# A change to a kernel

A Trainium2 kernel in Tile for eight cores. Each change is traced through the code before it is run; then its result is given, and at the end why.

## The inputs

From the reference program:

~~~python
kernel_name = 'mk_adj_ffn_d1_adj_r2_e0c368'
~~~

The reference program's inputs, by name, type and shape, before any split over the cores:

~~~text
x: bfloat16 [128, 64, 128]
adj: bfloat16 [64, 64]
L0_gnn_W1: bfloat16 [256, 128]
L0_gnn_b1: bfloat16 [256]
L0_gnn_g1: bfloat16 [256]
L0_gnn_be1: bfloat16 [256]
L0_gnn_W2: bfloat16 [128, 256]
L0_gnn_b2: bfloat16 [128]
L0_gnn_g2: bfloat16 [128]
L0_gnn_be2: bfloat16 [128]
L0_ffn_router_w: bfloat16 [8, 128]
L0_ffn_w1: bfloat16 [8, 341, 128]
L0_ffn_w2: bfloat16 [8, 128, 341]
L0_ffn_w3: bfloat16 [8, 341, 128]
~~~

## The kernel

This version passes the check below.

~~~python
import concourse.bass as bass
import concourse.tile as tile
from concourse import mybir
from concourse.libnrt import PhysicalAddress, fabric_of
from concourse.replica_groups import get_dma_mask_from_physical, logical_to_physical_core_id
BF = mybir.dt.bfloat16
F32 = mybir.dt.float32
AF = mybir.ActivationFunctionType
ALU = mybir.AluOpType
AX = mybir.AxisListType
ET = mybir.EngineType
EPS = 1e-5
TOK = 1024
NT = 8
E, H, C = 8, 341, 128
T, Q = 11, 31
NG = 2
KP = 124
NCH = NG * T
def input_shard_spec():
    return {"x": (("core_a", "core_b", "hbm"), None, None)}
def kernel(tc, ins, outs):
    nc = tc.nc
    with (
        tc.sbuf_pool(name="const", bufs=1) as cp,
        tc.sbuf_pool(name="act", bufs=4) as wp,
        tc.psum_pool(name="ps", bufs=1) as pp,
        tc.manual_schedule(engines={ET.PE, ET.Activation, ET.DVE, ET.Pool, ET.SP}),
    ):
        body(tc, nc, ins, outs[0], cp, wp, pp)
def body(tc, nc, ins, out, cp, wp, pp):
    V, S, G, PE = nc.vector, nc.scalar, nc.gpsimd, nc.tensor
    group = [list(range(8))]
    def sb(shape, dt, name, pool=cp, **kw):
        return pool.tile(shape, dt, name=name, **kw)
    def psum(name, tag, dt):
        return pp.tile([128, 512 if dt is F32 else 1024], dt, name=name, tag=tag, bufs={"g": 6, "w": 1, "d": 1}[tag])
    def psg(name, dt=F32):
        return psum(name, "g", dt)
    def psw(name, dt=F32):
        return psum(name, "w", dt)
    def psd(name, dt=F32):
        return psum(name, "d", dt)
    x_tok = sb([128, NT, C], BF, "x_tok")
    a2 = sb([128, 64], BF, "a2")
    xr = ins["x"].rearrange("b n c -> (b n) c").rearrange("(t p) c -> p t c", p=128)
    w1n = sb([128, 2, 128], BF, "w1n")
    w2n = sb([128, 256], BF, "w2n")
    rwn = sb([8, 128], BF, "rwn")
    bn = sb([128, 6], BF, "bn")
    nat = {nm: sb([KP, NG, T * C], BF, nm + "nat") for nm in ("w1", "w3")}
    nat["w2"] = sb([C, E, H], BF, "w2nat")
    for t in (0, 2):
        nc.sync.dma_start(out=x_tok[:, t:t + 2, :], in_=xr[:, t:t + 2, :])
    for b in range(2):
        nc.sync.dma_start(out=a2[64 * b:64 * b + 64, :], in_=ins["adj"][:, :])
    for t in (4, 6):
        nc.sync.dma_start(out=x_tok[:, t:t + 2, :], in_=xr[:, t:t + 2, :])
    nc.sync.dma_start(out=w1n[:], in_=ins["L0_gnn_W1"].rearrange("(j p) c -> p j c", p=128))
    nc.sync.dma_start(out=w2n[:], in_=ins["L0_gnn_W2"][:, :])
    nc.sync.dma_start(out=rwn[:], in_=ins["L0_ffn_router_w"][:, :])
    for nm in ("w1", "w3"):
        nc.sync.dma_start(
            out=nat[nm][:],
            in_=ins["L0_ffn_" + nm].rearrange("e h c -> (e h c)").rearrange("(g p f) -> p g f", g=NG, p=KP))
    nc.sync.dma_start(out=nat["w2"][:], in_=ins["L0_ffn_w2"].rearrange("e c h -> c e h"))
    rank = nc.sync.partition_id()
    epsc = sb([128, 1], F32, "epsc")
    V.memset(epsc[:], EPS)
    warm = sb([128, 1], F32, "warm")
    S.activation(warm[:], epsc[:], AF.Sqrt)
    ones_f = sb([128, 128], F32, "ones_f")
    id_f = sb([128, 128], F32, "id_f")
    a32 = sb([128, 128], F32, "a32")
    mhalf = sb([128, 4], F32, "mhalf")
    V.memset(mhalf[:], -0.5)
    G.memset(ones_f[:], 1.0)
    G.affine_select(out=id_f[:], in_=ones_f[:], compare_op=ALU.is_equal, fill=0.0, base=0,
                    pattern=[[-1, 128]], channel_multiplier=1)
    G.memset(a32[:], 0.0)
    G.dma_start(out=bn[:, 0:2], in_=ins["L0_gnn_g1"].rearrange("(j p) -> p j", p=128))
    G.dma_start(out=bn[:, 2:4], in_=ins["L0_gnn_be1"].rearrange("(j p) -> p j", p=128))
    jmat = sb([128, 1], BF, "jmat")
    V.memset(jmat[:], 1.0 / C)
    ident = sb([128, 128], BF, "ident")
    V.tensor_copy(ident[:], id_f[:])
    offd = sb([128, 128], F32, "offd")
    V.tensor_scalar(offd[:], id_f[:], -1.0, 1.0, ALU.mult, ALU.add)
    cmat = sb([128, 128], BF, "cmat")
    V.tensor_scalar(cmat[:], id_f[:], -1.0 / C, None, ALU.add)
    def keep_warm(ps, n):
        for _ in range(n):
            PE.matmul(ps[:, 0:128], lhsT=ident[:], rhs=ident[:], start=True, stop=True)
    idle0 = psd("idle0")
    keep_warm(idle0, 28)
    for b in (slice(0, 64), slice(64, 128)):
        G.tensor_tensor(a32[b, b], a2[b, :], id_f[b, b], ALU.add)
    dg = psg("dg")
    PE.matmul(dg[:, 0:1], lhsT=a32[:], rhs=ones_f[:, 0:1], start=True, stop=True)
    st = sb([128, NT, 6], F32, "st")
    mv = sb([128, NT, 2], F32, "mv")
    rstd = sb([128, NT], F32, "rstd")
    nmr = sb([128, NT], F32, "nmr")
    xh = sb([128, NT, C], BF, "xh")
    def ln_stats(t):
        V.bn_stats(st[:, t, :], x_tok[:, t, :])
    def ln_aggr(t):
        V.bn_aggr(mv[:, t, :], st[:, t, :])
    def ln_sqrt(hf):
        sl = slice(4 * hf, 4 * hf + 4)
        S.activation(rstd[:, sl], mv[:, sl, 1], AF.Sqrt, bias=epsc[:, 0:1], scale=1.0)
    def ln_rec(hf):
        sl = slice(4 * hf, 4 * hf + 4)
        V.reciprocal(rstd[:, sl], rstd[:, sl])
        V.scalar_tensor_tensor(nmr[:, sl], mv[:, sl, 0], -1.0, rstd[:, sl], ALU.mult, ALU.mult)
    def ln_apply(t, eng):
        if eng is S:
            S.activation(xh[:, t, :], x_tok[:, t, :], AF.Identity, bias=nmr[:, t:t + 1], scale=rstd[:, t:t + 1])
        else:
            eng.tensor_scalar(xh[:, t, :], x_tok[:, t, :], mv[:, t, 0:1], rstd[:, t:t + 1], ALU.subtract, ALU.mult)
    junk = sb([128, 128], F32, "junk")
    rsum = sb([128, 1], F32, "rsum")
    dinv = sb([128, 1], F32, "dinv")
    ahs = sb([128, 128], F32, "ahs")
    ahT = sb([128, 128], BF, "ahT")
    for t in range(4):
        ln_stats(t)
    for t in range(4):
        ln_aggr(t)
    ln_sqrt(0)
    V.scalar_tensor_tensor(junk[:], a32[:], 1.0, offd[:], ALU.mult, ALU.mult, accum_out=rsum[:])
    S.activation(dinv[:], dg[:, 0:1], AF.Sqrt, bias=rsum[:, 0:1], scale=1.0)
    ln_stats(4)
    ln_rec(0)
    V.reciprocal(dinv[:], dinv[:])
    ln_apply(1, G)
    ln_apply(2, S)
    ln_apply(3, S)
    V.tensor_scalar(ahs[:], a32[:], dinv[:, 0:1], None, ALU.mult)
    ln_apply(0, V)
    ln_stats(5)
    ahT_ps = psw("ahT_ps")
    wt_ps = psg("wt_ps", BF)
    xT_ps = psd("xT_ps", BF)
    for t in range(4):
        PE.transpose(xT_ps[:, t * 128:(t + 1) * 128], x_tok[:, t, :], ident[:])
    for j in range(2):
        PE.transpose(wt_ps[:, j * 128:(j + 1) * 128], w1n[:, j, :], ident[:])
    for j in range(2):
        PE.transpose(wt_ps[:, 256 + j * 128:256 + (j + 1) * 128], w2n[:, j * 128:(j + 1) * 128], ident[:])
    PE.transpose(wt_ps[:, 512:520], rwn[:], ident[0:8, 0:8])
    PE.transpose(ahT_ps[:, 0:128], ahs[:], id_f[:])
    for t in range(4, 8):
        PE.transpose(xT_ps[:, t * 128:(t + 1) * 128], x_tok[:, t, :], ident[:])
    keep_warm(psg("idle1"), 5)
    V.tensor_scalar(ahT[:], ahT_ps[:, 0:128], dinv[:, 0:1], None, ALU.mult)
    ln_stats(6)
    ln_stats(7)
    for t in range(4, 8):
        ln_aggr(t)
    ln_sqrt(1)
    w12T = sb([128, 520], BF, "w12T")
    S.copy(w12T[:], wt_ps[:, 0:520])
    ln_rec(1)
    ln_apply(4, G)
    for t in range(5, 8):
        ln_apply(t, V)
    G.dma_start(out=bn[:, 4:5], in_=ins["L0_gnn_g2"].rearrange("(j p) -> p j", p=128))
    G.dma_start(out=bn[:, 5:6], in_=ins["L0_gnn_be2"].rearrange("(j p) -> p j", p=128))
    aggT = sb([128, TOK], BF, "aggT")
    h_ps = [[None, None], [None, None]]
    st1 = sb([128, 2, 2, 6], F32, "st1")
    for nh in range(2):
        sl = slice(nh * 512, (nh + 1) * 512)
        ag = psg(f"ag{nh}")
        for t in range(4):
            PE.matmul(ag[:, t * 128:(t + 1) * 128], lhsT=xh[:, nh * 4 + t, :], rhs=ahT[:], start=True, stop=True)
        S.copy(aggT[:, sl], ag[:])
        for j in range(2):
            p = psg(f"h{j}{nh}")
            PE.matmul(p[:], lhsT=w12T[:, j * 128:(j + 1) * 128], rhs=aggT[:, sl], start=True, stop=True)
            V.bn_stats(st1[:, j, nh, :], p[:])
            h_ps[j][nh] = p
    xT = sb([128, 2, 512], BF, "xT")
    def reorder(eng, dst, src, **kw):
        d = dst.rearrange("c (a b p) -> c a p b", a=2, b=2)
        s = src.rearrange("c (a p b) -> c a p b", a=2, b=2)
        if kw:
            eng.activation(d, s, AF.Identity, **kw)
        else:
            eng.copy(d, s)
    wT = {"w1": sb([128, NCH, KP], BF, "w1T"), "w3": sb([128, NCH, KP], BF, "w3T"), "w2": sb([KP, NCH, C], BF, "w2T")}
    def wtrans(nm, j0, ps):
        n = min(8, NCH - j0)
        w, rows = (C, KP) if nm == "w2" else (KP, 128)
        for i in range(n):
            g, t = divmod(j0 + i, T)
            if nm == "w2":
                PE.transpose(ps[0:KP, i * w:(i + 1) * w], w2p[:, j0 + i, :, :].rearrange("c e q -> c (e q)"), ident[:])
            else:
                PE.transpose(ps[:, i * w:(i + 1) * w], nat[nm][:, g, t * C:(t + 1) * C], ident[0:KP, 0:KP])
        def evac(eng, a=0, b=n):
            d = wT[nm][:, j0 + a:j0 + b, :].rearrange("p a b -> p (a b)")
            (S.copy if eng is S else V.tensor_copy)(d, ps[0:rows, a * w:b * w])
        return evac
    def exchange(src, n, name):
        rcv = sb([128, 8, n], F32, name)
        with tc.collective(replica_groups=group, shared_outs=[rcv[:]], sems=1, stream=name) as cc:
            inc = cc.remote_dma_broadcast_einops(rcv[:], src, remote_sem=cc.sems[0], repeat="R p f -> S p R f")
            cc.wait_inc(cc.sems[0], inc, acquire=[rcv[:]])
        return rcv
    for hf in range(2):
        reorder(S, xT[:, hf, :], xT_ps[:, hf * 512:(hf + 1) * 512])
    rwc_ps = psw("rwc_ps")
    PE.matmul(rwc_ps[:, 0:8], lhsT=cmat[:], rhs=w12T[:, 512:520], start=True, stop=True)
    rwf = sb([128, 8], F32, "rwf")
    rwb = sb([128, 2, 8], BF, "rwb")
    r1 = exchange(st1[:].rearrange("p a b c -> p (a b c)"), 24, "bn1")
    V.tensor_copy(rwf[:], rwc_ps[:, 0:8])
    sel = sb([32, 32, Q], BF, "sel")
    G.tensor_copy(sel[:], id_f[0:32, 0:32].unsqueeze(2).to_broadcast([32, 32, Q]))
    wtrans("w1", 0, psg("tp0", BF))(S)
    ev = wtrans("w1", 16, psd("tp2", BF))
    ev1 = wtrans("w1", 8, psw("tp1", BF))
    ev1(S)
    ev(V)
    ev3 = [wtrans("w3", 0, psd("tp3", BF)), wtrans("w3", 16, psg("tp5", BF)), wtrans("w3", 8, psw("tp4", BF))]
    keep_warm(psg("idle3"), 8)
    V.tensor_copy(rwb[:, 0, :], rwf[:])
    bnf = sb([128, 6], F32, "bnf")
    V.tensor_copy(bnf[:], bn[:])
    V.tensor_tensor(rwb[:, 1, :], rwf[:], rwb[:, 0, :], ALU.subtract)
    w2p = sb([C, NCH, 4, Q], BF, "w2p")
    for g in range(NG):
        G.tensor_copy(w2p[:, g * T:(g + 1) * T, :, :],
                      nat["w2"][:, 4 * g:4 * g + 4, :].rearrange("c e (q t) -> c t e q", t=T))
    mv1 = sb([128, 2, 2], F32, "mv1")
    s1 = sb([128, 2], F32, "s1")
    nm1 = sb([128, 1], F32, "nm1")
    sh1 = sb([128, 1], F32, "sh1")
    nsh1 = sb([128, 1], F32, "nsh1")
    for j in range(2):
        V.bn_aggr(mv1[:, j, :], r1[:, :, 12 * j:12 * j + 12])
    S.activation(s1[:], mv1[:, :, 1], AF.Sqrt, bias=epsc[:, 0:1], scale=1.0)
    V.tensor_scalar(nm1[:], mv1[:, 0, 0:1], -1.0, None, ALU.mult)
    V.reciprocal(s1[:], s1[:])
    V.tensor_tensor(s1[:], s1[:], bnf[:, 0:2], ALU.mult)
    V.scalar_tensor_tensor(nsh1[:], mv1[:, 1, 0:1], s1[:, 1:2], bnf[:, 3:4], ALU.mult, ALU.subtract)
    S.activation(sh1[:], nm1[:], AF.Identity, bias=bnf[:, 2:3], scale=s1[:, 0:1])
    u = sb([128, 2, TOK], BF, "u")
    for nh in range(2):
        sl = slice(nh * 512, (nh + 1) * 512)
        S.activation(u[:, 0, sl], h_ps[0][nh][:], AF.Relu, bias=sh1[:, 0:1], scale=s1[:, 0:1])
        V.tensor_scalar(u[:, 1, sl], h_ps[1][nh][:], s1[:, 1:2], nsh1[:, 0:1], ALU.mult, ALU.max)
    ob = sb([128, 2, 512], BF, "ob")
    st2 = sb([128, 2, 6], F32, "st2")
    mvl = sb([128, 2], F32, "mvl")
    nml = sb([128, 1], F32, "nml")
    o_ps = []
    for nh in range(2):
        p = psg(f"o{nh}")
        for j in range(2):
            PE.matmul(p[:], lhsT=w12T[:, 256 + j * 128:256 + (j + 1) * 128],
                      rhs=u[:, j, nh * 512:(nh + 1) * 512], start=(j == 0), stop=(j == 1))
        V.bn_stats(st2[:, nh, :], p[:])
        o_ps.append(p)
    r2 = exchange(st2[:].rearrange("p a b -> p (a b)"), 12, "bn2")
    ev3[2](S)
    ev3[0](S)
    xc = []
    for hf in range(2):
        p = psg(f"xc{hf}")
        PE.matmul(p[:], lhsT=cmat[:], rhs=xT[:, hf, :], start=True, stop=False)
        xc.append(p)
    lg = psd("lg")
    def logits(src, w, start):
        for i in range(8):
            for k in range(2):
                PE.matmul(lg[:, i * 8:(i + 1) * 8], lhsT=src[:, i // 4, (i % 4) * 128:(i % 4 + 1) * 128],
                          rhs=w[:, k, :], start=start and i == 0 and k == 0, stop=False, skip_group_check=True)
    logits(xT, rwb, True)
    V.bn_aggr(mvl[:], st2[:].rearrange("p a b -> p (a b)"))
    V.tensor_scalar(nml[:], mvl[:, 0:1], -1.0, None, ALU.mult)
    reorder(S, ob[:, 0, :], o_ps[0][:], bias=nml[:, 0:1], scale=1.0)
    ev3[1](V)
    mv2 = sb([128, 2], F32, "mv2")
    s2 = sb([128, 1], F32, "s2")
    dm = sb([128, 1], F32, "dm")
    t2 = sb([128, 1], F32, "t2")
    t2b = sb([128, 1], BF, "t2b")
    cms = sb([128, 128], BF, "cms")
    ct2 = sb([128, 1], F32, "ct2")
    rsf = sb([128, 8], F32, "rsf")
    rsb = sb([128, 2, 8], BF, "rsb")
    V.bn_aggr(mv2[:], r2[:].rearrange("p a b -> p (a b)"))
    S.activation(s2[:], mv2[:, 1:2], AF.Sqrt, bias=epsc[:, 0:1], scale=1.0)
    reorder(S, ob[:, 1, :], o_ps[1][:], bias=nml[:, 0:1], scale=1.0)
    V.tensor_tensor(dm[:], mvl[:, 0:1], mv2[:, 0:1], ALU.subtract)
    V.reciprocal(s2[:], s2[:])
    V.tensor_tensor(s2[:], s2[:], bnf[:, 4:5], ALU.mult)
    V.tensor_scalar(cms[:], cmat[:], s2[:, 0:1], None, ALU.mult)
    V.scalar_tensor_tensor(t2b[:], dm[:], s2[:, 0:1], bnf[:, 5:6], ALU.mult, ALU.add)
    G.tensor_scalar(rsf[:], rwf[:], s2[:, 0:1], None, ALU.mult)
    G.tensor_copy(rsb[:, 0, :], rsf[:])
    G.tensor_tensor(rsb[:, 1, :], rsf[:], rsb[:, 0, :], ALU.subtract)
    V.scalar_tensor_tensor(t2[:], dm[:], s2[:, 0:1], bnf[:, 5:6], ALU.mult, ALU.add)
    ct_ps = psg("ct_ps")
    ev2 = wtrans("w2", 0, psg("tpw20", BF))
    idle2 = psw("idle2")
    keep_warm(idle2, 6)
    PE.matmul(xc[0][:], lhsT=cms[:], rhs=ob[:, 0, :], start=False, stop=True)
    PE.matmul(ct_ps[:, 0:1], lhsT=cmat[:], rhs=t2b[:], start=True, stop=True)
    PE.matmul(xc[1][:], lhsT=cms[:], rhs=ob[:, 1, :], start=False, stop=True)
    V.tensor_copy(ct2[:], ct_ps[:, 0:1])
    ev2(V, 0, 4)
    logits(ob, rsb, False)
    PE.matmul(lg[:, 0:64].rearrange("p (t e) -> p t e", e=8), lhsT=t2b[:, 0:1].to_broadcast([128, 128]),
              rhs=rwb[:, 0:1, :].to_broadcast([128, 8, 8]), start=False, stop=True, skip_group_check=True)
    keep_warm(idle2, 8)
    sq = [sb([128, 512], BF, f"sq{hf}") for hf in range(2)]
    xcs = [sb([128, 512], F32, f"xcs{hf}") for hf in range(2)]
    rs = sb([128, 4], F32, "rs")
    rr = sb([128, 8], F32, "rr")
    rb = sb([128, 8], BF, "rb")
    xhT = sb([128, 2, 512], BF, "xhT")
    vr = [None, None]
    rB = [None, None]
    def ln2_var(hf):
        vr[hf] = psg("vr0") if hf == 0 else psw("vr1")
        for t in range(4):
            PE.matmul(vr[hf][:, t:t + 1], lhsT=sq[hf][:, t * 128:(t + 1) * 128], rhs=jmat[:], start=True, stop=True)
    def ln2_bcast(hf):
        rB[hf] = psg("rB0") if hf == 0 else psw("rB1")
        for t in range(4):
            PE.matmul(rB[hf][:, t * 128:(t + 1) * 128], lhsT=rb[:, 4 * hf + t:4 * hf + t + 1].to_broadcast([128, 128]),
                      rhs=ident[:], start=True, stop=True)
    def ln2_out(hf):
        V.tensor_tensor(xhT[:, hf, :], rB[hf][:], xcs[hf][:], ALU.mult)
    dd, m8, d, th, den, ex, mk, em, em2 = ([sb([128, 4, 8], F32, f"{n}{h}") for h in range(2)]
                                       for n in ("dd", "m8", "d", "th", "den", "ex", "mk", "em", "em2"))
    gt = [sb([128, 4, 8], BF, f"gt{h}") for h in range(2)]
    s12 = [sb([128, 4, 1], F32, f"s12{h}") for h in range(2)]
    gtT = [sb([32, 128], BF, f"gtT{h}") for h in range(2)]
    gB = sb([KP, 2, NG, 512], BF, "gB")
    bc = lambda a: a.to_broadcast([128, 4, 8])
    def gates_max(h):
        l = lg[:, 32 * h:32 * h + 32].rearrange("p (t e) -> p t e", e=8)
        for t in range(4):
            V.max(m8[h][:, t, :], l[:, t, :])
        V.tensor_tensor(dd[h][:], l, bc(m8[h][:, :, 0:1]), ALU.subtract)
    def gates_mask(h):
        l = lg[:, 32 * h:32 * h + 32].rearrange("p (t e) -> p t e", e=8)
        V.tensor_tensor(mk[h][:], l, bc(m8[h][:, :, 1:2]), ALU.is_ge)
    def gates_a(h):
        V.tensor_tensor(d[h][:], dd[h][:], bc(rr[:, 4 * h:4 * h + 4].unsqueeze(2)), ALU.mult)
        S.activation(th[h][:], d[h][:], AF.Tanh, bias=zb[:, 0:1], scale=0.5)
    def gates_b(h):
        V.tensor_scalar(den[h][:], th[h][:], -1.0, 1.0, ALU.mult, ALU.add)
        V.reciprocal(den[h][:], den[h][:])
        V.scalar_tensor_tensor(ex[h][:], th[h][:], 1.0, den[h][:], ALU.add, ALU.mult)
        V.scalar_tensor_tensor(em2[h][:], mk[h][:], 1e-9, ex[h][:], ALU.add, ALU.mult)
        V.tensor_tensor(em[h][:], ex[h][:], mk[h][:], ALU.mult)
        V.tensor_reduce(s12[h][:, :, 0], em2[h][:], AX.X, ALU.add)
        V.reciprocal(s12[h][:], s12[h][:])
        V.tensor_tensor(gt[h][:], em[h][:], bc(s12[h][:]), ALU.mult)
    def gates_t(h):
        tp = psw(f"gtT_ps{h}", BF)
        PE.transpose(tp[0:32, 0:128], gt[h][:].rearrange("p t e -> p (t e)"), ident[:])
        V.tensor_copy(gtT[h][:], tp[0:32, 0:128])
    def gates_c(h, g, eng):
        gp = psg(f"gp{h}{g}")
        for t in range(4):
            k = t * 8 + 4 * g
            PE.matmul(gp[0:KP, t * 128:(t + 1) * 128], lhsT=sel[:, k:k + 4, :].rearrange("p a b -> p (a b)"),
                      rhs=gtT[h][:], start=True, stop=True)
        (S.copy if eng is S else V.tensor_copy)(gB[:, h, g, :], gp[0:KP, :])
        return gp
    zb = sb([128, 1], F32, "zb")
    vs = sb([128, 4], F32, "vs")
    x1T = sb([128, 2, 512], BF, "x1T")
    def resid(hf):
        G.tensor_scalar(x1T[:, hf, :], ob[:, hf, :], s2[:, 0:1], t2[:, 0:1], ALU.mult, ALU.add)
        G.tensor_tensor(x1T[:, hf, :], x1T[:, hf, :], xT[:, hf, :], ALU.add)
    y = {}
    vv, hg = {}, {}
    seq = [(hf, j) for hf in range(2) for j in range(NCH)]
    NB = 14
    def up(hf, j, copy):
        p1 = psg(f"p1_{hf}_{j}")
        PE.matmul(p1[0:KP, :], lhsT=wT["w1"][:, j, :], rhs=xhT[:, hf, :], start=True, stop=True)
        p3 = psg(f"p3_{hf}_{j}")
        PE.matmul(p3[0:KP, :], lhsT=wT["w3"][:, j, :], rhs=xhT[:, hf, :], start=True, stop=True)
        s = sb([KP, 512], BF, "s", wp, bufs=6)
        h3 = sb([KP, 512], BF, "h3", wp, bufs=6) if copy else p3
        v = sb([KP, 512], BF, "v", wp, bufs=NB)
        def act():
            S.activation(s[:], p1[0:KP, :], AF.Silu)
            if copy:
                S.copy(h3[:], p3[0:KP, :])
        def fin(c=slice(0, 512)):
            V.tensor_tensor(v[:, c], h3[0:KP, c], s[:, c], ALU.mult)
            vv[hf, j] = v
        return act, fin
    def gate(i, c=slice(0, 512)):
        hf, j = seq[i]
        if c.start == 0:
            hg[hf, j] = sb([KP, 512], BF, "hgt", wp, bufs=NCH + 4)
        eng = V if i % 5 in (1, 3) or i == 0 or i >= 2 * NCH - 3 else G
        eng.tensor_tensor(hg[hf, j][:, c], gB[:, hf, j // T, c], vv[hf, j][:, c], ALU.mult)
    ybank = lambda hf, t: (y[hf][t // 2 if hf else 0], (t % 2 if hf else t) * 128)
    def down(hf, j, t):
        b, o = ybank(hf, t)
        PE.matmul(b[:, o:o + 128], lhsT=hg[hf, j][:, t * 128:(t + 1) * 128], rhs=wT["w2"][:, j, :],
                  start=(j == 0 and o == 0), stop=False, skip_group_check=True)
    def down_x(hf, t):
        b, o = ybank(hf, t)
        PE.matmul(b[:, o:o + 128], lhsT=x1T[:, hf, t * 128:(t + 1) * 128], rhs=ident[:],
                  start=False, stop=True, skip_group_check=True)
    yo = [sb([128, 512], BF, f"yo{hf}") for hf in range(2)]
    gath = sb([128, 8, 2, 512], BF, "gath")
    rank0 = lambda arm: arm.logical - arm.logical % 8
    orow = out.rearrange("b n c -> (b n) c").rearrange("(r h a p b) c -> h a p r (b c)", r=8, h=2, a=2, b=2)
    def evac(hf, a0, a1):
        S.copy(yo[hf][:, a0 * 256:a1 * 256], y[hf][a0][:, 0:(a1 - a0) * 256])
    def send(cc, pieces):
        for arm in tc.SwitchCoreId([ET.Pool], n=128):
            r = arm.logical % 8
            dst = PhysicalAddress.from_phys(logical_to_physical_core_id(rank0(arm)))
            for k, hf, a0, a1 in pieces:
                cs = slice(a0 * 256, a1 * 256)
                g = gath[:, :, hf, cs]
                if r == 0:
                    if k == 0:
                        cc.wait_entry_barrier(synchronizes=[gath[:]])
                    cc.wait_inc(cc.sems[k], sum(
                        get_dma_mask_from_physical(logical_to_physical_core_id(arm.logical + q),
                                                   arm.pa.phys).bit_count() for q in range(1, 8)), acquire=[g])
                else:
                    cc.remote_dma(g[:, r, :], yo[hf][:, cs], remote_sem=cc.sems[k], pid=dst.pnc, routing_id=dst.rid,
                                  dma_engine_mask=get_dma_mask_from_physical(arm.pa.phys, dst.phys))
        pairs = [(hf, a, slice(a * 256, (a + 1) * 256)) for _, hf, a0, a1 in pieces for a in range(a0, a1)]
        with tc.If(rank == 0):
            for hf, a, ca in pairs:
                nc.sync.dma_start(out=orow[hf, a][:, 0:1, :], in_=yo[hf][:, ca].unsqueeze(1))
            for hf, a, ca in pairs:
                nc.sync.dma_start(out=orow[hf, a][:, 1:8, :], in_=gath[:, 1:8, hf, ca])
    def moe(cc):
        done, fin_prev = 0, None
        down_n = [0, 0]
        def downs(i, lag, a):
            if i - lag < down_n[a]:
                return
            h, k = seq[down_n[a]]
            down_n[a] += 1
            if k == 0 and h == 0 and a == 0:
                y[0] = [psd("y0")]
            if k == 0 and h == 1 and a == 0:
                y[1] = [psw("y1a"), psd("y1b")]
            for t in (2 * a, 2 * a + 1):
                down(h, k, t)
        for i, (hf, j) in enumerate(seq):
            copy = i in (0, 2, 4) or (5 < i < 18 and i % 2 == 0) or (i >= 18 and i % 3 == 0)
            act, fin = up(hf, j, copy)
            if i == 3:
                gates_c(0, 0, S)
            act()
            if i == 0:
                ln2_var(1)
                gates_b(0)
                V.tensor_scalar(vs[:], vr[1][:, 0:4], EPS, None, ALU.add)
                G.tensor_tensor(rr[:, 4:8], vs[:], mhalf[:], ALU.pow)
                G.tensor_copy(rb[:, 4:8], rr[:, 4:8])
                resid(1)
            if i == 2:
                gates_t(0)
            if i == 2 * NCH - 1:
                gate(done)
                done += 1
            if fin_prev:
                fin_prev()
            fin_prev = fin
            if i == 3:
                gate(0)
                done = 1
                gates_max(1)
                gates_mask(1)
            if i == 4:
                ev2(S, 4, 8)
            if i == 5:
                gates_a(1)
            if i == 7:
                gates_c(0, 1, S)
                ln2_bcast(1)
            if i == 8:
                ln2_out(1)
            if i == 10:
                gates_b(1)
            if i == 11:
                wtrans("w2", 8, psw("tpw21", BF))(S)
            if i == 13:
                wtrans("w2", 16, psw("tpw22", BF))(S)
            if i == 16:
                gates_t(1)
            if i in (18, 19):
                gates_c(1, i - 18, S)
            while i >= 4 and done < min(i - 1, 2 * i - 5):
                gate(done)
                done += 1
            if i >= 5:
                lag = min(8, 5 + (i - 5) // 3)
                downs(i, lag, 0)
                downs(i, lag if i < NCH + 8 else NCH, 1)
                if i == NCH + 7:
                    for t in range(4):
                        down_x(0, t)
                    evac(0, 0, 2)
                    send(cc, [(0, 0, 0, 2)])
        for c in (slice(0, 256), slice(256, 512)):
            fin_prev(c)
            for i in range(done, 2 * NCH):
                gate(i, c)
        while down_n[0] < 2 * NCH:
            downs(99, 0, 0)
            if down_n[0] < 2 * NCH:
                downs(99, 0, 1)
        for a in range(2):
            while down_n[a] < 2 * NCH:
                downs(99, 0, a)
            down_x(1, 2 * a)
            down_x(1, 2 * a + 1)
            evac(1, a, a + 1)
        send(cc, [(1, 1, 0, 1), (2, 1, 1, 2)])
    S.activation(sq[0][:], xc[0][:], AF.Square, bias=ct2[:, 0:1], scale=1.0)
    S.activation(xcs[1][:], xc[1][:], AF.Identity, bias=ct2[:, 0:1], scale=1.0)
    gates_max(0)
    V.tensor_scalar(xcs[0][:], xc[0][:], ct2[:, 0:1], None, ALU.add)
    ln2_var(0)
    S.activation(rs[:], vr[0][:, 0:4], AF.Sqrt, bias=epsc[:, 0:1], scale=1.0)
    S.activation(zb[:], rs[:, 3:4], AF.Silu, scale=0.0)
    with nc.allow_low_precision("scale of a bf16 activation"):
        V.reciprocal(rb[:, 0:4], rs[:])
    keep_warm(idle2, 8)
    ln2_bcast(0)
    keep_warm(idle2, 8)
    V.reciprocal(rr[:, 0:4], rs[:])
    gates_a(0)
    ln2_out(0)
    gates_mask(0)
    resid(0)
    S.activation(sq[1][:], xcs[1][:], AF.Square)
    with tc.collective(replica_groups=group, shared_outs=[gath[:]], sems=3, stream="out") as cc:
        moe(cc)
~~~

## The check

Each version is built for the chip and then run in the instruction-level simulator with its race detector on. The run must end, and the outputs must be finite and agree with the reference within bounds. A version can fail by a data race, a semaphore race, a deadlock, NaN or inf, wrong values, a read of memory that it has not written, or a refusal by the build. The simulator fills memory that was never written with NaN and refuses most reads of bytes that still belong to an earlier tile. Tile gives a tile its slot at its first write; tiles of one tag take their slots in the order in which the code first writes them, while other ready work may be reordered; a deadlock over slots is found when the kernel is built.

## Change 1, to the kernel above

~~~diff
--- before.py
+++ after.py
@@ -52,8 +52,8 @@
     nat["w2"] = sb([C, E, H], BF, "w2nat")
     for t in (0, 2):
         nc.sync.dma_start(out=x_tok[:, t:t + 2, :], in_=xr[:, t:t + 2, :])
-    for b in range(2):
-        nc.sync.dma_start(out=a2[64 * b:64 * b + 64, :], in_=ins["adj"][:, :])
+    G.dma_start(out=a2[:].rearrange("(b p) c -> b p c", b=2),
+                in_=ins["adj"][:, :].unsqueeze(0).to_broadcast([2, 64, 64]))
     for t in (4, 6):
         nc.sync.dma_start(out=x_tok[:, t:t + 2, :], in_=xr[:, t:t + 2, :])
     nc.sync.dma_start(out=w1n[:], in_=ins["L0_gnn_W1"].rearrange("(j p) c -> p j c", p=128))
@@ -139,6 +139,7 @@
     V.tensor_scalar(ahs[:], a32[:], dinv[:, 0:1], None, ALU.mult)
     ln_apply(0, V)
     ln_stats(5)
+    ln_stats(6)
     ahT_ps = psw("ahT_ps")
     wt_ps = psg("wt_ps", BF)
     xT_ps = psd("xT_ps", BF)
@@ -154,13 +155,12 @@
         PE.transpose(xT_ps[:, t * 128:(t + 1) * 128], x_tok[:, t, :], ident[:])
     keep_warm(psg("idle1"), 5)
     V.tensor_scalar(ahT[:], ahT_ps[:, 0:128], dinv[:, 0:1], None, ALU.mult)
-    ln_stats(6)
     ln_stats(7)
     for t in range(4, 8):
         ln_aggr(t)
-    ln_sqrt(1)
     w12T = sb([128, 520], BF, "w12T")
     S.copy(w12T[:], wt_ps[:, 0:520])
+    ln_sqrt(1)
     ln_rec(1)
     ln_apply(4, G)
     for t in range(5, 8):
~~~

### Trace

1. The diff, hunk by hunk.
 - Hunk 1: two `nc.sync` loads of `a2` halves become one `G.dma_start`. Its destination is `a2` viewed as [2, 64, 64] and its source is `adj` broadcast to [2, 64, 64]. It touches `a2`, the SP queue and the Pool queue.
 - Hunk 2: `ln_stats(6)` moves up on the Vector queue, before the `ahT` work. It touches `x_tok[:, 6, :]` and `st[:, 6, :]`.
 - Hunk 3: the old `ln_stats(6)` line goes, and `ln_sqrt(1)` moves below `S.copy(w12T...)`. It touches `rstd[:, 4:8]`, `mv`, `w12T` and `wt_ps`.

2. Shapes and bytes of the new load. `a2` is [128, 64] bf16, so a row is 128 bytes. `"(b p) c -> b p c", b=2` gives dims in rows and elements: b steps 64 rows, count 2; p steps 1 row, count 64; c steps 1 element, count 64. The source is `adj` [64, 64] with a leading step of 0, count 2. Both sides hold 8192 elements. For b=0, p=0 the target is partition 0; for b=0, p=63, partition 63; for b=1, p=0, partition 64; for b=1, p=63, partition 127. Every element of `a2` is named once, and the source may repeat, which the Trainium skill's DMA page allows.

3. Does the second dim of the destination address partitions? The DMA page of the Trainium skill warns that an SBUF-side pattern whose non-leading dim steps whole partitions takes its partition from dim 0 only. Taken literally, [64 rows, 2] would be the partition dim, and the 64 steps of p would run on inside partitions 0 and 64, to 64 × 128 = 8192 bytes past the start. Partitions 1 to 63 and 65 to 127 of `a2` would then stay unwritten, and `G.tensor_tensor(a32[b, b], a2[b, :], ...)` would read them.

4. Against that reading: the page's example is `(k p) f -> p k f`, which interchanges the two factors and cannot be one partition step. Here b and p stand in storage order, 64 rows × count 64 meeting the next b exactly, so the pair is the single dim [1 row, 128]. The destination is the whole contiguous tile; only the zero-step source needs b apart. Whether the lowering keeps the split dims or joins them is not in the printed lines. This remains an open risk.

5. Is the queue legal? A plain bf16 copy with no cast or transpose is allowed from GpSimd. The leading count of 2 confines it to few engines, which costs speed only. `a2` has no other writer now. The reader on Pool comes after `memset`, `affine_select` and the two `bn` loads; Tile tracks `a2` as a DMA write followed by reads, so both `tensor_tensor` calls wait on its completion.

6. `ln_stats(6)` earlier. It needs `x_tok[:, 6:8, :]`, loaded by SP at t=6, which waits on nothing from Vector. It writes six fp32 in `st[:, 6, :]`, read only by `ln_aggr(6)`, still later in code. Vector order is now stats 5, 6, `ahT`, stats 7, aggr 4 to 7. Each t from 0 to 7 is still computed once. PE's `ahT_ps` transpose needs `ahs`, written before stats 5, so no cycle forms.

7. `S.copy(w12T...)` before `ln_sqrt(1)`. Could Scalar block Vector in a loop? The copy waits for PE transposes into `wt_ps`: w1n, w2n and `rwn`, from SP loads and `ident`. These precede PE's `ahT_ps` transpose and need nothing from `ln_rec(1)`. Scalar then runs `ln_sqrt(1)` on `mv[:, 4:8, 1]`, written by aggr 4 to 7. `ln_rec(1)` follows on Vector and reads `rstd[:, 4:8]` after that write. The chain is PE, Scalar, Vector, with no return edge.

8. PSUM and slots: tags g, w and d see the same first writes in the same order, and no tile is added. `wt_ps` is read once by the copy as before. The data waits on the removed SP loads were only those for `a2`, which move with the new writer.

9. Weighing: hunks 2 and 3 keep every producer before its consumer. The riskiest access is the 3-D destination of `a2`. Its two outer dims form one uniform step over 128 partitions, and the tile is covered exactly under that reading; under the literal warning, unwritten partitions would be read. The forecast is a narrow pass, with that unwritten read as the main alternative.

Verdict before the run: it passes the check (chance of passing: 56 in 100).

### Result

The version read memory that it had not written, or went out of bounds.

~~~text
concourse.bass_interp.WorkerFailure: Worker process crashed during simulation: 1 (exit code 1), 2 (exit code 1), 3 (exit code 1), 4 (exit code 1), 5 (exit code 1), 6 (exit code 1), 7 (exit code 1), 8 (exit code 1)
Worker 1 raised ValueError: a2_106: access pattern [[4096, 2], [1, 4096]] at element offset 0, with 2-byte elements, spans bytes [0, 8192) of each partition, counted from the tensor's first byte there, but the tensor's bytes there are [0, 128). On trn2 a run past the end does not wrap into the next partition: it lands on whatever is allocated after the tensor in the same one. Keep the access inside the tensor, or allocate one tensor that covers the whole range
(The other workers' errors are in this exception's `raised`, and on stderr.)
~~~

## Trying a fix

Step 3 of the trace found this fault. In the message's [[4096, 2], [1, 4096]], 4096 is 64 rows of 64 elements and the second dim is p and c joined, so each of two partitions spans 8192 bytes where `a2` has 128. Every destination needs its partitions in dim 0.

~~~diff
--- before.py
+++ after.py
@@ -53,6 +53,6 @@
     for t in (0, 2):
         nc.sync.dma_start(out=x_tok[:, t:t + 2, :], in_=xr[:, t:t + 2, :])
-    G.dma_start(out=a2[:].rearrange("(b p) c -> b p c", b=2),
-                in_=ins["adj"][:, :].unsqueeze(0).to_broadcast([2, 64, 64]))
+    for b in range(2):
+        G.dma_start(out=a2[64 * b:64 * b + 64, :], in_=ins["adj"][:, :])
     for t in (4, 6):
         nc.sync.dma_start(out=x_tok[:, t:t + 2, :], in_=xr[:, t:t + 2, :])
~~~

Each load now names 64 partitions in dim 0 and 128 bytes in each, so the two together cover `a2` once and stay inside it. The load stays on the Pool queue, off SP, as the change wanted. Pool gains one more DMA ahead of its memsets, with no wait before it. The moved `ln_stats(6)` and `ln_sqrt(1)` keep producers before consumers, so a hidden second fault is unlikely but was not reached by the first run. Chance of passing: 90 in 100.

The patched version passed the check.

The run confirms that with 64 partitions in dim 0 of each destination the access stays inside `a2` and the outputs agree; the patched version was not run on a chip. It cures the fault. The load stays on the Pool queue, but the single DMA is given up for two. The moved `ln_stats(6)` and `ln_sqrt(1)` passed only together with this load, so neither is proven alone. No other printed SBUF-side DMA splits its partitions this way. The try's sentence that every destination needs its partitions in dim 0 is too strict by one case: a destination walked through a DGE shape register may step partitions in later dims.

## Why change 1 failed

The Trainium skill's DMA page gives the rule: the partition comes from dim 0 only, and a later dim that steps whole partitions or runs past the row stays in the same partition. Before the change, two loads into `a2[64 * b:64 * b + 64, :]` kept the partitions in dim 0 of each destination.

A chip would be harmed: the DMA page reports, as measured on trn2, that such a destination writes whatever is allocated after the tensor. This kernel itself was not run on a chip.

The trace in hindsight. Step 4 went wrong. Step 3 had the mechanism and even the number, "64 × 128 = 8192 bytes past the start". Step 4 then set it aside: "b and p stand in storage order", so "the pair is the single dim [1 row, 128]".

That assumed a merge of b with p, without checking; what merged was p with c. Storage order does not make dim 0 the partitions: the printed `-> b p c` leaves b first, and the DMA page's warning covers any non-leading dim that steps partitions, not only its interchanged example `(k p) f -> p k f`.

Step 9 rested the pass on that merge. Step 2 had already made the same mistake: it placed b=0, p=63 on partition 63 and b=1, p=63 on partition 127 by the flat indexing, and so found that every element of `a2` is named once. Steps 3 and 9 named the read of unwritten partitions by `G.tensor_tensor` as the failure to fear; the reported failure is the DMA's own access going out of bounds.

The patched version keeps hunks 2 and 3 and passes, which agrees with steps 6 and 7 that they keep each producer before its consumer.

To carry over. When a DMA's SBUF side is given a split partition axis, read the view's dim 0 as the only partition dim and compare the span of the later dims with the tile's bytes per partition, even where the split follows storage order. Only a destination walked through a DGE shape register is exempt.
